# Bounding the number of indirect DMAs outstanding on the GpSimd queue, for the token scatter into the expert buffer and the gather of expert outputs

A Trainium2 kernel in raw Bass, reviewed for correctness before it was run.

## The reference

~~~python
import numpy as np
import jax
import jax.numpy as jnp
def _softmax(x, axis=-1):
    return jax.nn.softmax(x, axis=axis)
def _gelu(x):
    return jax.nn.gelu(x, approximate=True)
def _silu(x):
    return jax.nn.silu(x)
def _sigmoid(x):
    return jax.nn.sigmoid(x)
def _layernorm(x, axis=-1, eps=1e-05):
    m = jnp.mean(x, axis=axis, keepdims=True)
    v = jnp.var(x, axis=axis, keepdims=True)
    return (x - m) / jnp.sqrt(v + eps)
def _scatter_add(tgt, idx, src, axis=0):
    return tgt.at[idx].add(src)
def _segment_sum(src, seg, n):
    return jax.ops.segment_sum(src, seg, n)
kernel_name = 'mk_prb_d1_jaxref_r8_bf7ebf'
def setup_inputs(seed: int=0):
    np.random.seed(seed)
    _w = jnp.asarray
    def _L0_attn_setup():
        import jax, jax.numpy as jnp
        import numpy as np
        DIM = 256
        STATE = 64
        DT_RANK = 128
        CHUNK = 64
        key = jax.random.key(seed)
        ks = jax.random.split(key, 8)
        B, L, D, N, R = (4, 256, DIM, STATE, DT_RANK)
        x = jax.random.normal(ks[0], (B, L, D), dtype=jnp.float32)
        norm_w = jnp.ones((D,), jnp.float32)
        norm_b = jnp.zeros((D,), jnp.float32)
        x_proj_w = jax.random.normal(ks[1], (R + 2 * N, D), jnp.float32) * (1.0 / np.sqrt(D))
        dt_proj_w = jax.random.normal(ks[2], (D, R), jnp.float32) * (1.0 / np.sqrt(R))
        dt_proj_b = jax.random.normal(ks[3], (D,), jnp.float32) * 0.01
        A_log = jnp.log(jnp.tile(jnp.arange(1, N + 1, dtype=jnp.float32)[None, :], (D, 1)))
        D_param = jnp.ones((D,), jnp.float32)
        out_proj_w = jax.random.normal(ks[4], (D, D), jnp.float32) * (1.0 / np.sqrt(D))
        return {'x': x, 'norm_w': norm_w, 'norm_b': norm_b, 'x_proj_w': x_proj_w, 'dt_proj_w': dt_proj_w, 'dt_proj_b': dt_proj_b, 'A_log': A_log, 'D_param': D_param, 'out_proj_w': out_proj_w}
    _L0_attn_in = _L0_attn_setup()
    def _L0_ffn_setup():
        import jax, jax.numpy as jnp
        import numpy as np
        from jax import lax
        HIDDEN = 256
        N_EXPERTS = 64
        TOP_K = 6
        N_GROUP = 8
        TOPK_GROUP = 4
        MOE_INTER = 128
        SHARED_INTER = 512
        ROUTED_SCALE = 2.5
        def relu2(x):
            r = jax.nn.relu(x)
            return r * r
        def _route(x2d, gate_w, gate_bias):
            T = x2d.shape[0]
            logits = jnp.einsum('th,eh->te', x2d.astype(jnp.float32), gate_w.astype(jnp.float32))
            scores = jax.nn.sigmoid(logits)
            scores_b = scores + gate_bias[None, :]
            grp = scores_b.reshape(T, N_GROUP, N_EXPERTS // N_GROUP)
            grp_score = lax.top_k(grp, 2)[0].sum(axis=-1)
            _, gidx = lax.top_k(grp_score, TOPK_GROUP)
            gmask = jax.nn.one_hot(gidx, N_GROUP, dtype=jnp.float32).sum(axis=1)
            emask = jnp.repeat(gmask, N_EXPERTS // N_GROUP, axis=1)
            masked = jnp.where(emask > 0, scores_b, -jnp.inf)
            _, eidx = lax.top_k(masked, TOP_K)
            w = jnp.take_along_axis(scores, eidx, axis=1)
            w = w / (w.sum(axis=-1, keepdims=True) + 1e-20) * ROUTED_SCALE
            route_w = jnp.zeros((T, N_EXPERTS), jnp.float32).at[jnp.arange(T)[:, None], eidx].set(w)
            return route_w
        key = jax.random.key(seed)
        ks = jax.random.split(key, 7)
        s_h = 1.0 / np.sqrt(HIDDEN)
        s_i = 1.0 / np.sqrt(MOE_INTER)
        s_s = 1.0 / np.sqrt(SHARED_INTER)
        return {'hidden_states': jax.random.normal(ks[0], (2, 64, HIDDEN), jnp.float32), 'gate_w': jax.random.normal(ks[1], (N_EXPERTS, HIDDEN), jnp.float32) * s_h, 'gate_bias': jax.random.normal(ks[2], (N_EXPERTS,), jnp.float32) * 0.1, 'w_up_shared': jax.random.normal(ks[3], (HIDDEN, SHARED_INTER), jnp.float32) * s_h, 'w_down_shared': jax.random.normal(ks[4], (SHARED_INTER, HIDDEN), jnp.float32) * s_s, 'w1_experts': jax.random.normal(ks[5], (N_EXPERTS, HIDDEN, MOE_INTER), jnp.float32) * s_h, 'w2_experts': jax.random.normal(ks[6], (N_EXPERTS, MOE_INTER, HIDDEN), jnp.float32) * s_i}
    _L0_ffn_in = _L0_ffn_setup()
    _d = {'L0_attn_x': _L0_attn_in['x'], 'L0_attn_norm_w': _L0_attn_in['norm_w'], 'L0_attn_norm_b': _L0_attn_in['norm_b'], 'L0_attn_x_proj_w': _L0_attn_in['x_proj_w'], 'L0_attn_dt_proj_w': _L0_attn_in['dt_proj_w'], 'L0_attn_dt_proj_b': _L0_attn_in['dt_proj_b'], 'L0_attn_A_log': _L0_attn_in['A_log'], 'L0_attn_D_param': _L0_attn_in['D_param'], 'L0_attn_out_proj_w': _L0_attn_in['out_proj_w'], 'L0_ffn_gate_w': _L0_ffn_in['gate_w'], 'L0_ffn_gate_bias': _L0_ffn_in['gate_bias'], 'L0_ffn_w_up_shared': _L0_ffn_in['w_up_shared'], 'L0_ffn_w_down_shared': _L0_ffn_in['w_down_shared'], 'L0_ffn_w1_experts': _L0_ffn_in['w1_experts'], 'L0_ffn_w2_experts': _L0_ffn_in['w2_experts']}
    _x0 = _d['L0_attn_x']
    _d['L0_attn_x'] = jax.random.normal(jax.random.fold_in(jax.random.key(seed), 1), (2, 1024, 256), dtype=_x0.dtype)
    del _x0
    return _d
def reference(L0_attn_x, L0_attn_norm_w, L0_attn_norm_b, L0_attn_x_proj_w, L0_attn_dt_proj_w, L0_attn_dt_proj_b, L0_attn_A_log, L0_attn_D_param, L0_attn_out_proj_w, L0_ffn_gate_w, L0_ffn_gate_bias, L0_ffn_w_up_shared, L0_ffn_w_down_shared, L0_ffn_w1_experts, L0_ffn_w2_experts):
    def _L0_attn_ref(x, norm_w, norm_b, x_proj_w, dt_proj_w, dt_proj_b, A_log, D_param, out_proj_w):
        import jax, jax.numpy as jnp
        import numpy as np
        DIM = 256
        STATE = 64
        DT_RANK = 128
        CHUNK = 64
        B, L, D = x.shape
        N = STATE
        mu = jnp.mean(x, axis=-1, keepdims=True)
        var = jnp.var(x, axis=-1, keepdims=True)
        xn = (x - mu) / jnp.sqrt(var + 1e-05) * norm_w + norm_b
        proj = xn @ x_proj_w.T
        R = dt_proj_w.shape[1]
        delta, B_ssm, C_ssm = jnp.split(proj, [R, R + N], axis=-1)
        delta = jax.nn.softplus(delta @ dt_proj_w.T + dt_proj_b)
        A = -jnp.exp(A_log)
        c_idx = jnp.arange(L) % CHUNK
        C_used = C_ssm[:, c_idx, :]
        def step(h, inp):
            dt, b, xt, c = inp
            dA = jnp.exp(dt[:, :, None] * A)
            h = dA * h + dt[:, :, None] * b[:, None, :] * xt[:, :, None]
            y = jnp.einsum('bdn,bn->bd', h, c)
            return (h, y)
        h0 = jnp.zeros((B, D, N), x.dtype)
        xs = (jnp.moveaxis(delta, 1, 0), jnp.moveaxis(B_ssm, 1, 0), jnp.moveaxis(xn, 1, 0), jnp.moveaxis(C_used, 1, 0))
        _, ys = jax.lax.scan(step, h0, xs)
        y = jnp.moveaxis(ys, 0, 1)
        return (y + x * D_param) @ out_proj_w.T
    def _L0_ffn_ref(hidden_states, gate_w, gate_bias, w_up_shared, w_down_shared, w1_experts, w2_experts):
        import jax, jax.numpy as jnp
        import numpy as np
        from jax import lax
        HIDDEN = 256
        N_EXPERTS = 64
        TOP_K = 6
        N_GROUP = 8
        TOPK_GROUP = 4
        MOE_INTER = 128
        SHARED_INTER = 512
        ROUTED_SCALE = 2.5
        def relu2(x):
            r = jax.nn.relu(x)
            return r * r
        def _route(x2d, gate_w, gate_bias):
            T = x2d.shape[0]
            logits = jnp.einsum('th,eh->te', x2d.astype(jnp.float32), gate_w.astype(jnp.float32))
            scores = jax.nn.sigmoid(logits)
            scores_b = scores + gate_bias[None, :]
            grp = scores_b.reshape(T, N_GROUP, N_EXPERTS // N_GROUP)
            grp_score = lax.top_k(grp, 2)[0].sum(axis=-1)
            _, gidx = lax.top_k(grp_score, TOPK_GROUP)
            gmask = jax.nn.one_hot(gidx, N_GROUP, dtype=jnp.float32).sum(axis=1)
            emask = jnp.repeat(gmask, N_EXPERTS // N_GROUP, axis=1)
            masked = jnp.where(emask > 0, scores_b, -jnp.inf)
            _, eidx = lax.top_k(masked, TOP_K)
            w = jnp.take_along_axis(scores, eidx, axis=1)
            w = w / (w.sum(axis=-1, keepdims=True) + 1e-20) * ROUTED_SCALE
            route_w = jnp.zeros((T, N_EXPERTS), jnp.float32).at[jnp.arange(T)[:, None], eidx].set(w)
            return route_w
        orig_shape = hidden_states.shape
        x2d = hidden_states.reshape(-1, HIDDEN)
        shared = jnp.einsum('ti,ih->th', relu2(jnp.einsum('th,hi->ti', x2d, w_up_shared)), w_down_shared)
        route_w = _route(x2d, gate_w, gate_bias)
        h = jnp.einsum('th,ehi->tei', x2d, w1_experts)
        a = relu2(h) * route_w[:, :, None].astype(x2d.dtype)
        routed = jnp.einsum('tei,eih->th', a, w2_experts)
        return (shared + routed).reshape(orig_shape)
    x = L0_attn_x
    xn = _layernorm(x, axis=-1)
    x = x + _L0_attn_ref(xn, L0_attn_norm_w, L0_attn_norm_b, L0_attn_x_proj_w, L0_attn_dt_proj_w, L0_attn_dt_proj_b, L0_attn_A_log, L0_attn_D_param, L0_attn_out_proj_w) + _L0_ffn_ref(xn, L0_ffn_gate_w, L0_ffn_gate_bias, L0_ffn_w_up_shared, L0_ffn_w_down_shared, L0_ffn_w1_experts, L0_ffn_w2_experts)
    return x
_drawn_inputs = setup_inputs
def setup_inputs(seed=0):
    import zlib
    import numpy as np
    out = dict(_drawn_inputs(seed))
    spreads = {'L0_attn_norm_w': (1.0, 0.2), 'L0_attn_norm_b': (0.0, 0.1), 'L0_attn_D_param': (1.0, 0.6)}
    factors = {'L0_attn_dt_proj_b': 8.0}
    for name, (base, spread) in spreads.items():
        noise = np.random.default_rng([zlib.crc32(name.encode()), seed]).standard_normal(out[name].shape)
        drawn = base * np.exp(spread * noise) if base else spread * noise
        out[name] = jnp.asarray(drawn.astype(out[name].dtype))
    for name, factor in factors.items():
        out[name] = (out[name] * factor).astype(out[name].dtype)
    return out
~~~

## The kernel before

This version passed the check below.

Parts that the change does not touch are left out, as marked.

~~~python
import numpy as np
import concourse.bass as bass
from concourse import mybir
from contextlib import ExitStack
P = 128
T = 2048
NBATCH = 2
L = T // NBATCH
D = 256
N = 64
RANK = 128
PERIOD = 64
EXPERTS, TOPK, GROUPS, TOPG = 64, 6, 8, 4
INTER, SHARED = 128, 512
SCALE = 2.5
EPS = 1e-5
BIG = 1e30
TT = T // P
BLK = 8
CH = D // BLK
PAIRS = CH // 2
SL = NBATCH * PAIRS
GRP = 8
PRE = 1
NPRE = PRE * SL
LATE = (BLK - 1) * SL + 7
COMB = 2
ON_PE = 4
EARLY = 16
MBUF = 3
NPAIR = 80
SLOTS = SL // 2 * (BLK - 1 - PRE)
REST = 14
FIRST = 2
DEFER = 0
NMT = 2 * NPAIR
NXT = NMT
DLEAD, GLEAD, ULEAD = 2, 4, 3
SUB = 4
NPK = 4
NGS = 4
GSLEAD = 8
YPART = {1: (0, 6), 3: (6, 11), 5: (11, 16)}
assert LATE == (BLK - 1) * SL + GSLEAD - 1 and NMT >= (T * TOPK + EXPERTS * (P - 1)) // P
PARTS = 3
ROWS = PARTS * 2 * SUB
RING = 18
def state_space_and_experts(nc, x, xprojT, dtT, vecs, A_l, outT, gateT, gbias, w_up, w_down, w_exp, out):
    f32, bf16 = mybir.dt.float32, mybir.dt.bfloat16
    i32, u32 = mybir.dt.int32, mybir.dt.uint32
    ALU, ACT, AX = mybir.AluOpType, mybir.ActivationFunctionType, mybir.AxisListType
    ctx = ExitStack()
    with ctx:
        def sb(name, shape, dt=f32):
            return ctx.enter_context(nc.sbuf_tensor(name, shape, dt))
        def sem(name):
            return ctx.enter_context(nc.semaphore(name))
        pk_d = nc.dram_tensor("pk_d", (NBATCH * D // (2 * SUB), P, 512), bf16, kind="Internal").ap()
        xg_d = nc.dram_tensor("xg_d", (NXT * P, D), f32, kind="Internal").ap()
        xs_d = nc.dram_tensor("xs_d", (T, D), f32, kind="Internal").ap()
        yg_d = nc.dram_tensor("yg_d", (NMT * P, D), f32, kind="Internal").ap()
        g_d = nc.dram_tensor("g_d", (D, NBATCH, L), f32, kind="Internal").ap()
        ys_d = nc.dram_tensor("ys_d", (D, NBATCH, L), f32, kind="Internal").ap()
        map_d = nc.dram_tensor("map_d", (2 * P, 1), u32, kind="Internal").ap()
        X = sb("X", [P, TT, D])
        XN = sb("XN", [P, TT, D])
        xnT = sb("xnT", [P, 2, T])
        vec = sb("vec", [P, 2, 4])
        wn = sb("wn", [P, TT, TOPK])
        slot = sb("slot", [P, TOPK, TT], i32)
        emap = sb("emap", [1, 2 * P], u32)
        ident = sb("ident", [P, P])
        Aneg = sb("Aneg", [P, P + PAIRS])
        Acur = sb("Acur", [P, NBATCH, PAIRS])
        B2 = sb("B2", [P, T])
        CB = sb("CB", [P, NBATCH, PERIOD, 32])
        H = sb("H", [P, 2 * GRP, L])
        U = sb("U", [P, 4, L])
        GS = sb("GS", [P, 2, L])
        PK = sb("PK", [P, NPK, 512], bf16)
        sel = sb("sel", [P, SUB, P], bf16)
        YS = sb("YS", [P, 2, P])
        XG = sb("XG", [P, MBUF, 2, D])
        WE = sb("WE", [P, MBUF, 2, 2 * INTER + D])
        W1 = WE[:, :, :, 0:2 * INTER].rearrange("p a u (k i) -> p a u k i", k=2)
        W2 = WE[:, :, :, 2 * INTER:]
        XT = sb("XT", [P, 2, 2, P])
        RL = sb("RL", [P, 2, P])
        AS = sb("AS", [P, 2, P])
        YO = sb("YO", [P, MBUF, 2, D])
        ps = ctx.enter_context(nc.psum_tensor("ps", [P, 8, 512], f32))
        xn2T = H[:, 0:4, :].rearrange("p (h b) t -> p h (b t)", h=2)
        dpre = H[:, 4:6, :].rearrange("p b t -> p (b t)")
        Wproj = H[:, 6, 0:768].rearrange("p (k m) -> p k m", k=2)
        Wdt = H[:, 6, 768:1024]
        Wgate = U[:, 3, 0:128].rearrange("p (k m) -> p k m", k=2)
        XN2 = H[:, 8:12, :].rearrange("p a (b c) -> p (a b) c", c=D)
        flat = lambda a: a.rearrange("p a t -> p (a t)").bitcast(bf16).rearrange("p (a t) -> p a t", t=L)
        z_t = [U[:, 0, :], H[:, 7, :], U[:, 3, :], H[:, 7, :]]
        e_t = [U[:, 1, :], H[:, 14, :], U[:, 2, :], H[:, 14, :]]
        upper = lambda a: a.bitcast(bf16).rearrange("p (t two) -> p t two", two=2)[:, :, 1]
        u_t = [H[:, 13, :], H[:, 15, :]]
        l_t = [H[:, 8, :], H[:, 10, :]]
        prt3 = [flat(GS[:, :, :]), flat(H[:, 11:13, :])]
        prt = [flat(H[:, 9:10, :]), YO[:, 0:2, :, :].rearrange("p m u d -> p (m u d)").bitcast(bf16)
               .rearrange("p (a t) -> p a t", t=L)]
        gslot = [X[:, 4 * n:4 * n + 4, :].rearrange("p a d -> p (a d)") for n in range(NGS)]
        wup = WE[:, 0, :, :]
        wdn = WE[:, 1, :, :].rearrange("p u (k m) -> p (u k) m", k=2)
        hid = [WE[:, 2, 0, :], WE[:, 2, 1, :], XG[:, 0, :, :].rearrange("p u d -> p (u d)"),
               XG[:, 1, :, :].rearrange("p u d -> p (u d)")]
        scaled = [XT[:, u, k, :] for u in range(2) for k in range(2)] + [RL[:, 0, :], RL[:, 1, :], AS[:, 0, :], AS[:, 1, :]]
        wo = sb("wo", [P, 2, D])
        dwo = sb("dwo", [P, 2, D])
        yT = X[:, :, :].rearrange("p a d -> p (a d)").rearrange("p (h b t) -> p h b t", h=2, b=NBATCH)
        sc = U[:, 2, :]
        scb = U[:, 0, :]
        ra = U[:, 1, :]
        rb = H[:, 7, :]
        OH = [H[:, 8 + k // 2, k % 2 * 512:(k % 2 + 1) * 512].bitcast(bf16) for k in range(TOPK)]
        pos = H[:, 11, :]
        tot = H[:, 12, :]
        rc = H[:, 13, :]
        small = H[:, 14, 0:832]
        weighted = [U[:, 1, :], U[:, 3, :], U[:, 2, :]]
        setup = XT[:, :, :, :].rearrange("p u k t -> p (u k t)")
        tri = setup[:, 0:64]
        iota_e = setup[:, 64:128]
        bias_b = setup[:, 128:192]
        pid = setup[:, 192:194]
        ltri = setup[:, 200:264].bitcast(bf16)
        onesb = setup[:, 264:328].bitcast(bf16)
        st6 = sb("st6", [P, TT, 6])
        mapv = sb("mapv", [P, 2], u32)
        mv = sb("mv", [P, TT, 2])
        rstd = sb("rstd", [P, 2, TT])
        nwt = sb("nwt", [P, 2, TT])
        rtmp = sb("rtmp", [P, 2, TT])
        s_x = [sem(f"x_loaded{c}") for c in range(4)]
        w_in = sem("w_in")
        bias_in = sem("bias_in")
        alog_in = sem("alog_in")
        wend_in = sem("wend_in")
        wsh_in = sem("wsh_in")
        x_again = sem("x_again")
        sh_mm = sem("sh_mm")
        sh_copied = sem("sh_copied")
        xs_stored = sem("xs_stored")
        zeros_stored = sem("zeros_stored")
        zero_set = sem("zero_set")
        consts = sem("consts")
        gate_exp = sem("gate_exp")
        stats_ready = sem("stats_ready")
        sqrt_ready = sem("sqrt_ready")
        xn_ready = sem("xn_ready")
        job_done = sem("job_done")
        xnT_evac = sem("xnT_evac")
        xn2T_evac = sem("xn2T_evac")
        logits_mm = sem("logits_mm")
        act_evac = sem("act_evac")
        dve_evac = sem("dve_evac")
        proj_mm = sem("proj_mm")
        a_exp = sem("a_exp")
        z_ready = sem("z_ready")
        exp_ready = sem("exp_ready")
        ln_ready = sem("ln_ready")
        dt_done = sem("dt_done")
        g_done = sem("g_done")
        first_t = sem("first_part_of_dt")
        first_g = sem("first_part_of_g")
        rest_t = sem("rest_of_dt")
        rest_g = sem("rest_of_g")
        second_t = sem("second_part_of_dt")
        second_g = sem("second_part_of_g")
        split_t = sem("split_of_dt")
        split_g = sem("split_of_g")
        xn2_ready = sem("xn2_ready")
        oh_sc = sem("oh_sc")
        wn_summed = sem("wn_summed")
        pos_ready = sem("pos_ready")
        parts_stored = sem("parts_stored")
        oh_ready = sem("oh_ready")
        prefix_mm = sem("prefix_mm")
        map_ready = sem("map_ready")
        map_stored = sem("map_stored")
        map_loaded = sem("map_loaded")
        slots_ready = sem("slots_ready")
        scattered = sem("scattered")
        chain = sem("chain")
        pchain = sem("pchain")
        aneg_ready = sem("aneg_ready")
        dt_bcast = sem("dt_bcast")
        g_bcast = sem("g_bcast")
        a_ready = sem("a_ready")
        g_used = sem("g_used")
# ... lines 196 to 228 left out
        s_y = [sem(f"y_{k}_loaded") for k in ("first_half", "second_half", "last_block", "last_groups")]
        s_g = [sem(f"rows_gathered{b}") for b in range(RING)]
        s_os = [sem(f"out_stored{b}") for b in range(2)]
        def row(n):
            n %= RING
            return WE[:, n // 4, n % 4 // 2, n % 2 * D:(n % 2 + 1) * D] if n < 12 else XG[:, (n - 12) // 2, n % 2, :]
        def at_least_0(value):
# ... lines 236 to 278 left out
        PAIR_SLOT = [n for n in range(FIRST, SLOTS - 2) if (n - FIRST) % REST != REST - 1][:NPAIR]
# ... lines 280 to 291 left out
        JOBS = ([(kind, 2 * g + h, who) for g in range(4) for kind, who in (("xn2T", "dve"), ("xnT", "act")) for h in range(2)]
# ... lines 293 to 297 left out
        JN = {(k, q): n for n, (k, q, _) in enumerate(JOBS)}
# ... lines 299 to 303 left out
        SH_FIRST, SH_LAST = 12, 24
# ... lines 305 to 309 left out
        def _(sp):
# ... lines 311 to 353 left out
                    src = prt[q % 2][:, kind, :] if a == 2 else prt3[q % 2][:, 2 * kind + a, :]
                    dst = pk_d.rearrange("s (c k f a) t -> (s c) k f a t", k=2, f=2, a=4)
                    c0 = b * D + h * P
                    sp.dma_start(dst[c0:c0 + P, kind, :, a], src.rearrange("p (f t) -> p f t", f=2))\
                        .then_inc(parts_stored, 16)
                if kind == 1:
                    sp.dma_start(g_d[h * P:(h + 1) * P, b, :], l_t[q % 2]).then_inc(g_stored, 16)
            for q in range(2):
                store_parts(q, 0, split_t, first_t, second_t)
            for q in range(2):
                store_parts(q, 1, split_g, first_g, second_g)
            sp.wait_ge(parts_stored, 16 * 12)
            sp.wait_ge(zeros_stored, 16 * 11)
            for n in range(NPK - 1):
                load_sub(0, n)
            store_zeros(7, NXT // 8)
            sp.wait_ge(aneg_ready, 2)
            load_rates(0, 0)
            sp.wait_ge(map_ready, 1)
            for c in range(2):
                sp.dma_start(map_d[c * P:(c + 1) * P, :],
                             mapv[:, c:c + 1]).then_inc(map_stored, 16)
            sp.wait_ge(map_stored, 32)
            sp.dma_start(emap[:, :], map_d.rearrange("a b -> b a")).then_inc(map_loaded, 16)
            sp.wait_ge(map_loaded, 16)
            for q in range(2, 4):
                store_parts(q, 0, split_t, first_t, second_t)
            for q in range(2, 4):
                store_parts(q, 1, split_g, first_g, second_g)
            sp.wait_ge(parts_stored, 16 * 24)
            sp.wait_ge(g_stored, 16 * 4)
            def load_inputs(p):
                sp.dma_start(XG[:, p % MBUF, :, :],
                             xg_d[p * 2 * P:(p + 1) * 2 * P, :].rearrange("(u p) d -> p u d", p=P))\
                    .then_inc(s_mx[p % MBUF], 16)
            def experts_of(p):
                return [sp.value_load(emap[0:1, bass.ds(p * 2 + u, 1)], min_val=0, max_val=EXPERTS - 1)
                        for u in range(2)]
            def load_weights(es, p):
                for u in range(2):
                    sp.dma_start(WE[:, p % MBUF, u, :],
                                 w_exp[bass.ds(es[u], 1)].rearrange("e p n -> (e p) n")).then_inc(s_we[p % MBUF], 16)
            def store_group(F, blk, s):
                par = s // GRP % 2
                sp.wait_ge(y_evac, F + 1)
                b, half = (s // PAIRS), (s // GRP) % 2
                for d2 in range(2):
                    dst = ys_d.rearrange("(k w g q) b (r c) -> k w b q r g c", k=BLK, w=2, q=2, r=PERIOD)
                    dst = dst[bass.ds(blk, 1), half, b, d2].rearrange("k r g c -> (k r) g c")
                    src = YS[d2:P - 1 + d2:2, par, :].rearrange("r (g c) -> r g c", g=GRP)
                    sp.dma_start(dst, src).then_inc(s_ys[par], 16)
            def body(it, moe):
                for s in range(SL):
                    if it == 0 and s == 20:
                        sp.wait_ge(sh_copied, TT)
                        sp.dma_start(xs_d.rearrange("(k p) d -> p k d", p=P), X[:, :, :]).then_inc(xs_stored, 16)
                    if it == BLK - 2 and s == 0:
                        sp.dma_start(XN[:, :, :], xs_d.rearrange("(k p) d -> p k d", p=P)).then_inc(x_again, 16)
                    if it == PRE and s == 2 * FIRST - 4:
                        sp.wait_ge(scattered, 16 * TT * TOPK)
                        for p in range(MBUF):
                            load_inputs(p)
                            load_weights(experts_of(p), p)
                    if s % PAIRS == 0:
                        if not beyond(it, s + PAIRS):
                            sp.wait_ge(scan_done, it * SL + s)
                            load_rates(it + s // PAIRS, 1 - s // PAIRS)
                    if s % SUB == 0:
                        q = s // SUB + NPK - 1
                        if not beyond(it, q * SUB):
                            sp.wait_ge(dt_bcast, it * SL + (q - NPK + 1) * SUB + 1)
                            load_sub(it + q // (SL // SUB), q % (SL // SUB))
                    c = s + GSLEAD
                    if not beyond(it, c) and g_rows_dma(it, c):
                        n = by_gpsimd(it, c - 2 * NGS)
                        sp.wait_ge(xs_stored, 16)
                        if not isinstance(n, int) or it * SL + c - 2 * NGS >= NPRE:
                            sp.wait_ge(u_pool, n + 3)
                        load_g(it + c // SL, c % SL)
                    if s % GRP == GRP - 1:
                        F = it * 4 + s // GRP - 1
                        if not (isinstance(F, int) and F < 0):
                            ps_, pblk = ((s - GRP), it) if s >= GRP else (s - GRP + SL, it - 1)
                            store_group(F, pblk, ps_)
                    if it == BLK - 1 and s == 2 * GRP - 1:
                        sp.wait_ge(u_pool, by_gpsimd(BLK, 0) + 2)
                        for par in range(2):
                            sp.wait_ge(s_ys[par], 32 * ((BLK - 1) * 2))
                        sp.dma_start(yT[:, 0, :, :], ys_d[0:P, :, :]).then_inc(s_y[0], 16)
                        sp.dma_start(yT[0:P - CH, 1, :, :], ys_d[P:D - CH, :, :]).then_inc(s_y[1], 16)
                    if it == BLK - 1 and s == 26:
                        for par in range(2):
                            sp.wait_ge(s_ys[par], 32 * (BLK * 2 - 1))
                        sp.dma_start(yT[P - CH:, 1, 0, :], ys_d[D - CH:D, 0, :]).then_inc(s_y[2], 16)
                    if moe and s % 2 == 1:
                        n = (it - PRE) * (SL // 2) + s // 2
                        done, taken = pair_in(n - 2), pair_in(n)
                        if done is not None and done + MBUF < NPAIR:
                            es = experts_of(done + MBUF)
                            sp.wait_ge(moe_L2, done + 2)
                            load_weights(es, done + MBUF)
                        if taken is not None and taken + MBUF < NPAIR:
                            sp.wait_ge(moe_T, taken + 1)
                            load_inputs(taken + MBUF)
                        if done is not None:
                            sp.wait_ge(moe_out, done + 3)
                            sp.dma_start(yg_d[done * 2 * P:(done + 1) * 2 * P, :].rearrange("(u p) d -> p u d", p=P),
                                         YO[:, done % MBUF, :, :]).then_inc(s_mo[done % MBUF], 16)
            for it in range(PRE):
                body(it, False)
            for it in range(PRE, BLK - 1):
                body(it, True)
            body(BLK - 1, False)
            sp.wait_ge(s_ys[0], 32 * (BLK * 2))
            sp.dma_start(yT[P - CH:P - CH // 2, 1, 1, :], ys_d[D - CH:D - CH // 2, 1, :]).then_inc(s_y[3], 16)
            store_group(BLK * 4 - 1, BLK - 1, SL - GRP)
            sp.wait_ge(s_ys[1], 32 * (BLK * 2))
            sp.dma_start(yT[P - CH // 2:, 1, 1, :], ys_d[D - CH // 2:D, 1, :]).then_inc(s_y[3], 16)
            for k in range(TT):
                sp.wait_ge(out_ready, k + 1)
                sp.dma_start(out[k * P:(k + 1) * P, :], XN[:, k, :]).then_inc(s_os[k % 2], 16)
            for par in range(2):
                sp.wait_ge(s_os[par], 16 * TT // 2)
            for par in range(MBUF):
                sp.wait_ge(s_mo[par], 16 + 16 * len(range(par, NPAIR, MBUF)))
                sp.wait_ge(s_mx[par], 16 * len(range(par, NPAIR, MBUF)))
                sp.wait_ge(s_we[par], 32 * len(range(par, NPAIR, MBUF)))
        @block.gpsimd
        def _(pool):
            nc.gpsimd.memset(CB[:, :, :, :], 0.0).then_inc(zero_set, 1)
            nc.gpsimd.memset(ident[:, :], 0.0).then_inc(pchain, 1)
            nc.gpsimd.memset(sel[:, :, :], 0.0).then_inc(pchain, 1)
            pool.wait_ge(pchain, 1)
            nc.gpsimd.affine_select(out=ident[:, :], in_=ident[:, :], compare_op=ALU.not_equal, fill=1.0,
                                    base=0, pattern=[[-1, P]], channel_multiplier=1).then_inc(consts, 1)
            nc.gpsimd.memset(tri, 1.0).then_inc(pchain, 1)
            nc.gpsimd.memset(ltri, 1.0).then_inc(pchain, 1)
            nc.gpsimd.memset(onesb, 1.0).then_inc(consts, 1)
            nc.gpsimd.memset(YS[:, 0, 0:1], 0.0).then_inc(u_pool, 2)
            nc.gpsimd.memset(YS[:, 0, 1:2], 0.0).then_inc(moe_L2, 1)
            nc.gpsimd.memset(YS[:, 0, 2:3], 0.0).then_inc(moe_out, 2)
            for par in range(MBUF):
                nc.gpsimd.memset(YS[:, 0, 3 + par:4 + par], 0.0).then_inc(s_mo[par], 16)
            nc.gpsimd.iota(iota_e, pattern=[[1, EXPERTS]], base=0, channel_multiplier=0,
                           allow_small_or_imprecise_dtypes=True).then_inc(consts, 1)
            nc.gpsimd.iota(pid, pattern=[[P, 2]], base=0, channel_multiplier=1,
                           allow_small_or_imprecise_dtypes=True).then_inc(consts, 1)
            pool.wait_ge(pchain, 4)
            tv = tri.rearrange("p (g h) -> p g h", g=GROUPS)
            nc.gpsimd.affine_select(out=tv, in_=tv, compare_op=ALU.is_gt, fill=0.0, base=0,
                                    pattern=[[1, GROUPS], [-1, GROUPS]], channel_multiplier=0)\
                .then_inc(consts, 1)
            nc.gpsimd.affine_select(out=ltri, in_=ltri, compare_op=ALU.is_gt, fill=0.0, base=0,
                                    pattern=[[1, P]], channel_multiplier=-1).then_inc(consts, 1)
            pool.wait_ge(consts, 6)
            for a in range(PARTS):
                for g in range(4):
                    pool.wait_ge(sel_ready, 4 * a + g)
                    v = sel[32 * g:32 * g + 32, :, :].rearrange("p j (h n) -> p j h n", h=2)
                    nc.gpsimd.affine_select(out=v, in_=v, compare_op=ALU.not_equal, fill=1.0, base=-2 * SUB * a,
                                            pattern=[[-2, SUB], [-1, 2], [0, N]], channel_multiplier=1)\
                        .then_inc(sel_ready, 1)
            pool.wait_ge(sel_ready, 4 * PARTS)
            def scatter(n):
                k, t = n // TT, n % TT
                pool.indirect_dma_start(xg_d, bass.IndirectOffsetOnAxis(ap=slot[:, k, t:t + 1].bitcast(u32), axis=0),
                                        XN[:, t, :], None).then_inc(scattered, 16)
            def body(it):
                for s in range(SL):
                    c = s + GLEAD
                    if not beyond(it, c) and on_gpsimd(it, c):
                        rows = gslot[dma_slot(c)] if g_rows_dma(it, c) else GS[:, act_slot(c), :]
                        if g_rows_dma(it, c):
                            pool.wait_ge(s_gs[dma_slot(c)], (by_dma(it, c) - dma_slot(c)) * 32 // NGS + 32)
                        else:
                            pool.wait_ge(g_copied, 2 * by_act(it, c) + 2)
                        pool.wait_ge(scan_done, it * SL + c - 3)
                        b = c // PAIRS % NBATCH
                        nc.gpsimd.tensor_tensor(U[:, c % 4, :], rows, B2[:, b * L:(b + 1) * L],
                                                ALU.mult).then_inc(u_pool, 1)
                    i = it * SL + c - NPRE
                    if 0 <= i < 4 * (DEFER // 3) and i % 4 != 2:
                        scatter(TT * TOPK - DEFER + i // 4 * 3 + min(i % 4, 2))
                    n = it * SL + c - (LATE - EARLY)
                    if n == 0:
                        for par in range(MBUF):
                            pool.wait_ge(s_mo[par], 16 + 16 * len(range(par, NPAIR, MBUF)))
                    if 0 <= n < EARLY:
                        gather(n)
            def gather(n):
                t, k = n // TOPK, n % TOPK
                if t >= 3 and k < ON_PE:
                    pool.wait_ge(rows_summed, t - 2)
                elif t >= 3:
                    pool.wait_ge(comb, added(t - 3, k))
                pool.indirect_dma_start(row(n), None, yg_d,
                                        bass.IndirectOffsetOnAxis(ap=slot[:, k, t:t + 1].bitcast(u32), axis=0))\
                    .then_inc(s_g[n % RING], 16)
            def weight(k):
                pool.wait_ge(oh_ready, TOPK)
                if k >= 2:
                    pool.wait_ge(wn_summed, k - 1)
                nc.gpsimd.tensor_tensor(weighted[k % 2], OH[k], sc, ALU.mult).then_inc(oh_sc, 1)
            for k in range(TOPK):
                weight(k)
            pool.wait_ge(slots_ready, 1)
            pool.wait_ge(zeros_stored, 16 * (NXT // 8 + 4))
            for n in range(TT * TOPK - DEFER):
                scatter(n)
            for it in range(PRE):
                body(it)
            for it in range(PRE, BLK - 1):
                body(it)
            body(BLK - 1)
            for n in range(EARLY, TT * TOPK):
                gather(n)
        @block.scalar
        def _(act):
            act.wait_ge(stats_ready, 1)
            nc.scalar.activation(rstd[:, :, :], rtmp[:, :, :], ACT.Sqrt).then_inc(sqrt_ready, 1)
            for t in range(TT):
                act.wait_ge(xn_ready, t + 1)
                nc.scalar.activation(XN2[:, t, :], XN[:, t, :], ACT.Copy, scale=rstd[:, 1, t:t + 1]).then_inc(xn2_ready, 1)
            for q in range(8):
                act.wait_ge(job_done, JN["xnT", q] + 1)
                h, g4 = q % 2, q // 2
                nc.scalar.copy(xnT[:, h, 512 * g4:512 * g4 + 512], ps[:, job_bank(JN["xnT", q]), :])\
                    .then_inc(act_evac, 1)
            for q in range(4):
                n = JN["dpre", q]
                act.wait_ge(job_done, n + 1)
                nc.scalar.copy(dpre[:, 512 * q:512 * q + 512], ps[:, job_bank(n), :]).then_inc(act_evac, 1)
            def log_of_one_plus(q):
                act.wait_ge(exp_ready, q + 1)
                if q >= 2:
                    act.wait_ge(g_stored, 16 * 2)
                nc.scalar.activation(l_t[q % 2], e_t[q], ACT.Ln, bias=1.0).then_inc(ln_ready, 1)
            def exp_of(q):
                act.wait_ge(z_ready, q + 1)
                nc.scalar.activation(e_t[q], e_t[q], ACT.Exp).then_inc(exp_ready, 1)
            def first_part(q, kind):
                act.wait_ge(g_done if kind else dt_done, q + 1)
                if q >= 2:
                    act.wait_ge(parts_stored, 16 * 12)
                nc.scalar.copy(prt3[q % 2][:, 2 * kind, :], upper(l_t[q % 2] if kind else z_t[q]))\
                    .then_inc(first_g if kind else first_t, 1)
            def second_part(q, kind):
                act.wait_ge(rest_g if kind else rest_t, q + 1)
                nc.scalar.copy(prt3[q % 2][:, 2 * kind + 1, :], upper(u_t[q % 2] if kind else e_t[q]))\
                    .then_inc(second_g if kind else second_t, 1)
            exp_of(0)
            exp_of(1)
            log_of_one_plus(0)
            log_of_one_plus(1)
            first_part(0, 0)
            first_part(1, 0)
            first_part(0, 1)
            first_part(1, 1)
            for q in range(2):
                n = JN["logit", q]
                act.wait_ge(job_done, n + 1)
                nc.scalar.activation(U[:, 2, q * 512:(q + 1) * 512], ps[:, job_bank(n), :], ACT.Exp, scale=-1.0)\
                    .then_inc(act_evac, 1)
            second_part(0, 0)
            second_part(1, 0)
            second_part(0, 1)
            second_part(1, 1)
            act.wait_ge(w_in, 80)
            nc.scalar.activation(Aneg[:, 0:P], Aneg[:, 0:P], ACT.Exp).then_inc(a_exp, 1)
            for q in range(4):
                n = JN["B", q]
                act.wait_ge(job_done, n + 1)
                nc.scalar.copy(B2[:, 512 * q:512 * q + 512], ps[:, job_bank(n), :]).then_inc(act_evac, 1)
            act.wait_ge(wend_in, 16)
            for h in range(2):
                nc.scalar.activation(dwo[:, h, :], wo[:, h, :], ACT.Copy, scale=vec[:, h, 3:4]).then_inc(dwo_ready, 1)
            def shared_steps(first, last):
                for s in range(first, last):
                    q, i = s // 8, s % 8
                    bank = ps[:, shared_bank(s), :]
                    if i < 4:
                        n = 4 * q + i
                        act.wait_ge(up_mm, n + 1)
                        nc.scalar.activation(bank, bank, ACT.Relu).then_inc(up_relu, 1)
                        act.wait_ge(up_relu, n + 1)
                        nc.scalar.activation(hid[i], bank, ACT.Square).then_inc(up_sq, 1)
                    else:
                        t = 4 * q + i - 4
                        act.wait_ge(sh_mm, t + 1)
                        nc.scalar.copy(X[:, t, :], bank[:, 0:D]).then_inc(sh_copied, 1)
            shared_steps(0, SH_FIRST)
            for q in range(4):
                n = JN["prefix", q]
                act.wait_ge(job_done, n + 1)
                dst = pos if q < 2 else tot
                nc.scalar.copy(dst[:, 512 * (q % 2):512 * (q % 2) + 512], ps[:, job_bank(n), :]).then_inc(act_evac, 1)
            shared_steps(SH_FIRST, 20)
            exp_of(2)
            exp_of(3)
            shared_steps(20, 21)
            log_of_one_plus(2)
            log_of_one_plus(3)
            shared_steps(21, 22)
            first_part(2, 0)
            first_part(3, 0)
            first_part(2, 1)
            first_part(3, 1)
            shared_steps(22, 23)
            second_part(2, 0)
            second_part(3, 0)
            shared_steps(23, SH_LAST)
            second_part(2, 1)
            second_part(3, 1)
            def decay(it, c):
                b, pair = c // PAIRS % NBATCH, c % PAIRS
                if pair == 0:
                    act.wait_ge(s_acur[b], (it + c // SL + 1) * 16)
                act.wait_ge(dt_bcast, it * SL + c + 1)
                nc.scalar.activation(a_tile(c), a_tile(c), ACT.Exp, scale=Acur[:, b, pair:pair + 1]).then_inc(a_ready, 1)
            def turn(h, b, first, last):
                yv = yT[:, h, b, :].rearrange("p (r c) -> p c r", r=PERIOD)[:, first:last, :]
                zv = xnT[:, h, b * L:(b + 1) * L].rearrange("p (c r) -> p c r", r=PERIOD)[:, first:last, :]
                nc.scalar.copy(zv, yv).then_inc(y_turned, 1)
            def scale_ident(m):
                t, k = m // ON_PE, m % ON_PE
                if m == 0:
                    act.wait_ge(consts, 1)
                    act.wait_ge(slots_ready, 1)
                if t >= 2:
                    act.wait_ge(rows_summed, t - 1)
                nc.scalar.activation(scaled[m % len(scaled)], ident[:, :], ACT.Copy, scale=wn[:, t, k:k + 1])\
                    .then_inc(scaled_ident, 1)
            def evac_group(F, par):
                if isinstance(F, int) and F < 0:
                    return
                act.wait_ge(y_filled, F + 1)
                act.wait_ge(s_ys[par], at_least_0((F - par) * 16))
                nc.scalar.copy(YS[:, par, :], ps[:, 7, 0:P]).then_inc(y_evac, 1)
            def body(it, moe):
                for s in range(SL):
                    if not beyond(it, s + DLEAD):
                        decay(it, s + DLEAD)
                    if it == 0 and s % 2 == 1 and SH_LAST + s // 2 < 2 * TT:
                        shared_steps(SH_LAST + s // 2, SH_LAST + s // 2 + 1)
                    i = s // 2
                    n = (it - PRE) * (SL // 2) + i
                    done, middle, taken = ((pair_in(n - k) if moe and s % 2 == 0 else None) for k in (2, 1, 0))
                    if done is not None:
                        outputs(done)
                    if middle is not None:
                        m = middle + 1
                        act.wait_ge(moe_L1, m)
                        nc.scalar.activation(RL[:, :, :], ps[:, 4, 0:2 * P].rearrange("p (u t) -> p u t", u=2), ACT.Relu)\
                            .then_inc(moe_relu, 1)
                        act.wait_ge(moe_relu, m)
                        act.wait_ge(moe_L2, m)
                        nc.scalar.activation(AS[:, :, :], RL[:, :, :], ACT.Square).then_inc(moe_sq, 1)
                    if taken is not None:
                        act.wait_ge(moe_T, taken + 1)
                        nc.scalar.copy(XT[:, :, :, :].rearrange("p u k t -> p (u k t)"), ps[:, 6, :]).then_inc(moe_xT, 1)
                    for k, c in copies(it, s):
# ... lines 715 to 749 left out
        def _(dve):
# ... lines 751 to 755 left out
            V = nc.vector
# ... lines 757 to 972 left out
            def combine(t, k):
                n = t * TOPK + k
                dve.wait_ge(s_g[n % RING], 16 * (n // RING + 1))
                if t == 0 and k == ON_PE:
                    dve.wait_ge(x_again, 16)
# ... lines 978 to 1010 left out
        def _(pe):
# ... lines 1012 to 1144 left out
            def body(it, moe):
                for s in range(SL):
# ... lines 1147 to 1180 left out
                    F = it * 4 + s // GRP - 1
# ... lines 1182 to 1193 left out
            def add_row(t, k):
# ... lines 1195 to 1199 left out
                pe.wait_ge(scaled_ident, t * ON_PE + k + 1)
                pe.wait_ge(s_g[n % RING], 16 * (n // RING + 1))
                ins = mm(sums(t), scaled[(t * ON_PE + k) % len(scaled)], row(n), start=(k == 0), stop=(k == ON_PE - 1))
                if k == ON_PE - 1:
# ... lines 1204 to 1246 left out
def kernel(**inputs):
# ... lines 1248 to 1270 left out
    args = [nc.dram_tensor(k, v.shape, mybir.dt.from_np(v.dtype), kind="ExternalInput").ap() for k, v in arrays.items()]
    args.append(nc.dram_tensor("out_dram", (T, D), mybir.dt.float32, kind="ExternalOutput").ap())
# ... lines 1273 to 1276 left out
~~~

## The change

GpSimd issues 96 indirect scatters into `xg_d` and later 96 indirect gathers from `yg_d`, and the earlier version could queue many of them at once. The new constant `IN_FLIGHT = 2` keeps at most two outstanding, so descriptor generation does not run far ahead of the DMA engines. Before each DMA the queue waits on the completion semaphore of the one issued two places earlier. Scatters use the running count in `scattered`; gathers use the ring semaphores `s_g`.

~~~diff
--- before.py
+++ after.py
@@ -26,8 +26,9 @@
 LATE = (BLK - 1) * SL + 7
 COMB = 2
 ON_PE = 4
 EARLY = 16
+IN_FLIGHT = 2
 MBUF = 3
 NPAIR = 80
 SLOTS = SL // 2 * (BLK - 1 - PRE)
 REST = 14
@@ -515,8 +516,10 @@
                         .then_inc(sel_ready, 1)
             pool.wait_ge(sel_ready, 4 * PARTS)
             def scatter(n):
                 k, t = n // TT, n % TT
+                if n >= IN_FLIGHT:
+                    pool.wait_ge(scattered, 16 * (n - IN_FLIGHT + 1))
                 pool.indirect_dma_start(xg_d, bass.IndirectOffsetOnAxis(ap=slot[:, k, t:t + 1].bitcast(u32), axis=0),
                                         XN[:, t, :], None).then_inc(scattered, 16)
             def body(it):
                 for s in range(SL):
@@ -545,8 +548,11 @@
                 if t >= 3 and k < ON_PE:
                     pool.wait_ge(rows_summed, t - 2)
                 elif t >= 3:
                     pool.wait_ge(comb, added(t - 3, k))
+                if n >= IN_FLIGHT:
+                    landed = n - IN_FLIGHT
+                    pool.wait_ge(s_g[landed % RING], 16 * (landed // RING + 1))
                 pool.indirect_dma_start(row(n), None, yg_d,
                                         bass.IndirectOffsetOnAxis(ap=slot[:, k, t:t + 1].bitcast(u32), axis=0))\
                     .then_inc(s_g[n % RING], 16)
             def weight(k):
~~~

## The check

The check is the build for the chip, then a run in the instruction-level simulator with its race detector on. The run must end, and the outputs must be finite and agree with the reference within bounds. The ways it can end:

A. it passes
B. a data race: two accesses to the same memory (SBUF, PSUM or DRAM) that nothing orders, a PSUM bank conflict among them
C. a semaphore race: a wait that different increments can meet, or an increment or clear that is not ordered with a wait and can change what the wait sees
D. deadlock or hang: instructions wait on each other for ever, whether the build finds the cycle, the simulator stops, or the run times out
E. NaN or inf turns up in an output or on the way
F. wrong values: finite, but they differ from the reference by more than the check allows
G. a read of memory that was never written or still holds another tile's data, or an access out of bounds
H. the build refuses the kernel: no space, an operand or instruction that the hardware rules do not allow, or a check of the builder such as low-precision accumulation
I. the chip stops the program with an error

## The review, before the run

The change only adds waits on the GpSimd queue. It removes no ordering and moves no buffer, so the risks are blocking, and whether each wait names one well-defined set of increments.

**Scatter waits.** `scatter(n)` runs for n = 0..95, since `DEFER = 0` and TT * TOPK = 16 * 6. Every scatter does `.then_inc(scattered, 16)` on one shared semaphore. Before scatter n the queue executes `pool.wait_ge(scattered, 16 * (n - IN_FLIGHT + 1))`, which is 16 * (n - 1).

At n = 2 the wait is for 16. Scatters 0 and 1 have both been issued, and nothing has waited for either. The semaphore will receive 32 increments in total: 16 from scatter 0 and 16 from scatter 1. The Trainium skill's DMA page says the increment of 16 is sixteen separate +1 writes from engines that finish independently. It also says that two DMAs in flight on one semaphore can satisfy a wait meant for the first. Eight from each scatter reach 16 while neither has landed.

The same holds at every later n up to 95. At n = 10 the wait is for 144 with scatters 0..9 issued. That is up to 160 increments, and the last 32 come from two unordered DMAs. So 94 waits can each be met by different increments. Sharing the Pool queue does not order the two completions.

No data hangs on this intermediate count. `XN` and `slot` are only read, and the consumer on SP uses the full total, `sp.wait_ge(scattered, 16 * TT * TOPK)`. Values would therefore be right. A detector that checks which increments satisfy a wait still has reason to object.

**How the rest of the file treats DMA counts.** In these places the visible code waits on a DMA semaphore at a value that all issued DMAs together make:
- `parts_stored` at 16 * 12 before the next batch of stores;
- `zeros_stored` at 16 * 11 before `store_zeros(7, ...)`;
- `map_stored` at 32;
- `s_y` split into four semaphores, and `s_g` into eighteen.

The new scatter wait breaks that pattern.

**Gather waits.** `landed = n - IN_FLIGHT` is checked with `s_g[landed % RING]` at `16 * (landed // RING + 1)`. With RING = 18, gathers n-2 and n-1 sit on different semaphores. The next gather on the same slot is n+16, which is not yet issued. For n = 20, landed = 18, so slot 0 is waited to 32. Gather 0 was already confirmed at n = 2, so only gather 18 can supply the second 16. These waits are exact.

**Deadlock.** Each new wait depends only on a DMA already issued by the same queue. Scatters need `slots_ready` and `zeros_stored`, both waited before the loop. `body(0)` on GpSimd starts later, after scatter 93 or so. None of the scatter prerequisites depends on that body. Closed.

**Buffer reuse.** `row(n)` is still guarded by `rows_summed` or `comb`. The `XN` reload at `it == BLK - 2` follows SP's full `scattered` wait in the earlier trip `it == PRE`. The `yg_d` reads still follow the `s_mo` waits at n == 0. Unchanged and safe.

**Indices, build and numerics.** `n` is a Python integer in both functions and the guards `n >= IN_FLIGHT` prevent negative targets. The largest target, 16 * 94 = 1504, is below the 1536 already used. No shape, dtype or arithmetic changes, and no uninitialised read appears.

**Least trusted place:** `pool.wait_ge(scattered, 16 * (n - IN_FLIGHT + 1))`, a partial count on one semaphore with two DMAs in flight. It passes only if the checker treats completions on one Pool queue as ordered.

Chances: A 24%, B 2%, C 68%, D 3%, E 0.5%, F 1%, G 0.5%, H 0.5%, I 0.5%.

Forecast: C

## The result

The version failed with a semaphore race.

~~~text
SemaphoreRace: Pool (I-3593) waits for semaphore $152 scattered >= 16, which can be met by Pool (I-3587) (incremented it to 16) and also by Pool (I-3590) (incremented it to 32): on hardware the wait may pass after either.
~~~

## The repair

A later version passed the same check. Against the failing version:

~~~diff
--- before.py
+++ after.py
@@ -180,19 +180,19 @@
         wn_summed = sem("wn_summed")
         pos_ready = sem("pos_ready")
         parts_stored = sem("parts_stored")
         oh_ready = sem("oh_ready")
         prefix_mm = sem("prefix_mm")
         map_ready = sem("map_ready")
         map_stored = sem("map_stored")
         map_loaded = sem("map_loaded")
         slots_ready = sem("slots_ready")
-        scattered = sem("scattered")
+        scattered = [sem(f"scattered{b}") for b in range(IN_FLIGHT)]
         chain = sem("chain")
         pchain = sem("pchain")
         aneg_ready = sem("aneg_ready")
         dt_bcast = sem("dt_bcast")
         g_bcast = sem("g_bcast")
         a_ready = sem("a_ready")
         g_used = sem("g_used")
         u_pool = sem("u_pool")
         scan_done = sem("scan_done")
@@ -405,19 +405,20 @@
                     sp.dma_start(dst, src).then_inc(s_ys[par], 16)
             def body(it, moe):
                 for s in range(SL):
                     if it == 0 and s == 20:
                         sp.wait_ge(sh_copied, TT)
                         sp.dma_start(xs_d.rearrange("(k p) d -> p k d", p=P), X[:, :, :]).then_inc(xs_stored, 16)
                     if it == BLK - 2 and s == 0:
                         sp.dma_start(XN[:, :, :], xs_d.rearrange("(k p) d -> p k d", p=P)).then_inc(x_again, 16)
                     if it == PRE and s == 2 * FIRST - 4:
-                        sp.wait_ge(scattered, 16 * TT * TOPK)
+                        for b in range(IN_FLIGHT):
+                            sp.wait_ge(scattered[b], 16 * TT * TOPK // IN_FLIGHT)
                         for p in range(MBUF):
                             load_inputs(p)
                             load_weights(experts_of(p), p)
                     if s % PAIRS == 0:
                         if not beyond(it, s + PAIRS):
                             sp.wait_ge(scan_done, it * SL + s)
                             load_rates(it + s // PAIRS, 1 - s // PAIRS)
                     if s % SUB == 0:
                         q = s // SUB + NPK - 1
@@ -512,21 +513,21 @@
                     pool.wait_ge(sel_ready, 4 * a + g)
                     v = sel[32 * g:32 * g + 32, :, :].rearrange("p j (h n) -> p j h n", h=2)
                     nc.gpsimd.affine_select(out=v, in_=v, compare_op=ALU.not_equal, fill=1.0, base=-2 * SUB * a,
                                             pattern=[[-2, SUB], [-1, 2], [0, N]], channel_multiplier=1)\
                         .then_inc(sel_ready, 1)
             pool.wait_ge(sel_ready, 4 * PARTS)
             def scatter(n):
                 k, t = n // TT, n % TT
                 if n >= IN_FLIGHT:
-                    pool.wait_ge(scattered, 16 * (n - IN_FLIGHT + 1))
+                    pool.wait_ge(scattered[n % IN_FLIGHT], 16 * (n // IN_FLIGHT))
                 pool.indirect_dma_start(xg_d, bass.IndirectOffsetOnAxis(ap=slot[:, k, t:t + 1].bitcast(u32), axis=0),
-                                        XN[:, t, :], None).then_inc(scattered, 16)
+                                        XN[:, t, :], None).then_inc(scattered[n % IN_FLIGHT], 16)
             def body(it):
                 for s in range(SL):
                     c = s + GLEAD
                     if not beyond(it, c) and on_gpsimd(it, c):
                         rows = gslot[dma_slot(c)] if g_rows_dma(it, c) else GS[:, act_slot(c), :]
                         if g_rows_dma(it, c):
                             pool.wait_ge(s_gs[dma_slot(c)], (by_dma(it, c) - dma_slot(c)) * 32 // NGS + 32)
                         else:
                             pool.wait_ge(g_copied, 2 * by_act(it, c) + 2)
~~~

## Why

**The fault.** Two lines make it together. Every scatter increments one shared semaphore with `.then_inc(scattered, 16)`. The added guard, `pool.wait_ge(scattered, 16 * (n - IN_FLIGHT + 1))`, then waits for a partial count of it while two scatters may still be outstanding.

**Arithmetic.** With `IN_FLIGHT = 2` the target is 16 * (n - 1). It equals 16 only at n = 2, so the message's `scattered >= 16` belongs to scatter(2).

- scatter(0) and scatter(1) have no guard, because `if n >= IN_FLIGHT` is false for both.
- When Pool reaches the wait of scatter(2), both have been issued and neither has been waited for.
- They are the only increments of `scattered` so far. They match the message's "incremented it to 16" and "incremented it to 32".
- The wait was meant to mean "scatter(0) has landed", but nothing makes all of scatter(0)'s increments arrive before any of scatter(1)'s. Issue order on the Pool queue is not completion order.

The form repeats for n = 3 to 95: at scatter n, n DMAs have been issued and n - 1 DMAs' worth of increments is asked for. The message shows only the first of these waits. What the checker would say of the others is not shown.

The version before the change used the same semaphore and passed. Its only wait, `sp.wait_ge(scattered, 16 * TT * TOPK)`, asks for 1536, which is all 96 scatters. No subset can reach that total.

**The repair.** Three lines belong together.

- `scattered = [sem(f"scattered{b}") for b in range(IN_FLIGHT)]` gives each of the two places in flight its own semaphore.
- `.then_inc(scattered[n % IN_FLIGHT], 16)` sends even and odd scatters to different ones.
- `pool.wait_ge(scattered[n % IN_FLIGHT], 16 * (n // IN_FLIGHT))` waits for every increment so far issued on that one.

At n = 2 the wait is for 16 on semaphore 0, where only scatter(0) has been issued. At n = 3 it is for 16 on semaphore 1, where only scatter(1) has. At n = 4 it is for 32 on semaphore 0, from scatters 0 and 2. Scatter 2 was issued only after scatter 0 was confirmed, so each wait has one possible set of increments.

This is a cure, not a silencing. Each wait now proves that scatter n - 2 has landed, which no guard on the shared count did. The limit of two outstanding scatters is kept.

**Follow-up edit.** On SP, the loop of `sp.wait_ge(scattered[b], 16 * TT * TOPK // IN_FLIGHT)` is needed because the single semaphore no longer exists. It asks for 768 on each, which is 48 scatters times 16. It keeps the old ordering before `load_inputs` and plays no part in the fault.

**Not involved.** The gather guard on `s_g[landed % RING]` was added by the same change and left as it was, and the repaired version passed with it. Gathers n - 2 and n - 1 already used different semaphores out of eighteen.

**Not settled.** The evidence does not show whether the failing version's output would have been correct, since the reported failure is the race.

## On a chip

The Trainium skill's DMA page says a DMA's 16 is made of separate engine completions, so on a chip this wait can pass on a mix from both scatters while neither has fully landed. By the code shown, wrong data is unlikely here: the guard protects no buffer, and SP reads `xg_d` only after the full count of 1536. What is lost is the guarantee that at most two scatters are unfinished; no chip run is shown.

## The review in hindsight

The review named the cause, the line and the letter. The deciding step was counting who could have incremented by the first guarded trip: "At n = 2 the wait is for 16. Scatters 0 and 1 have both been issued, and nothing has waited for either." The message reports exactly that wait and that pair. It also separated the two added guards correctly. The scatter one shares a semaphore, while for the gathers "n-2 and n-1 sit on different semaphores", and the repair left the gather guard alone.

Two details are loose, and neither changes the forecast.

- The review says body(0) starts "after scatter 93 or so". With `DEFER = 0`, `for n in range(TT * TOPK - DEFER)` issues all 96 first, so it starts after scatter 95.
- At n = 10 it says "the last 32 come from two unordered DMAs". This understates the ambiguity. No earlier guard proved any particular scatter complete, so the up to 16 missing increments may be spread over older scatters too.

## What to carry to other kernels

When a change throttles DMAs by waiting for an earlier one, list every DMA that can have been issued on that semaphore, from any queue, by the time the wait passes. If they add up to more than the target, and those beyond it may be issued before the counted ones are confirmed, the wait does not say which one landed, even when all come from one queue. Give each place in flight its own semaphore and wait for everything issued on it so far; a wait that needs every increment ever made on a shared semaphore does not have this ambiguity. When a semaphore is split this way, split the final total for its consumers as well.
